# A change to a kernel

A Trainium2 kernel in raw Bass. Each change is traced through the code before it is run; then its result is given, and at the end why.

## The inputs

From the reference program:

~~~python
kernel_name = 'mk_sandwich_d1_jaxref_r8_62fee7'
~~~

The reference program's inputs, by name, type and shape:

~~~text
L0_attn_x: float32 [32, 256, 128]
L0_attn_Wq: float32 [128, 1024]
L0_attn_Wk: float32 [128, 1024]
L0_attn_Wv: float32 [128, 1024]
L0_attn_Wo: float32 [1024, 128]
L0_attn_Wf: float32 [128, 16]
L0_attn_bf: float32 [16]
L0_attn_Wg: float32 [128, 1024]
L0_attn_qnw: float32 [1024]
L0_attn_knw: float32 [1024]
L0_attn_onw: float32 [64]
L0_attn_kconv_w: float32 [1024, 4]
L0_attn_vconv_w: float32 [1024, 4]
L0_ffn_n1_w: float32 [128]
L0_ffn_n2_w: float32 [128]
L0_ffn_wq: float32 [128, 128]
L0_ffn_wk: float32 [128, 128]
L0_ffn_wv: float32 [128, 128]
L0_ffn_wo: float32 [128, 128]
L0_ffn_qn_w: float32 [8]
L0_ffn_kn_w: float32 [8]
L0_ffn_gate_w: float32 [4, 128]
L0_ffn_e0_up: float32 [256, 128]
L0_ffn_e0_down: float32 [128, 256]
L0_ffn_e1_w1: float32 [256, 128]
L0_ffn_e1_w2: float32 [256, 128]
L0_ffn_e1_down: float32 [128, 256]
L0_ffn_e2_l1: float32 [256, 128]
L0_ffn_e2_l2: float32 [256, 256]
L0_ffn_e2_l3: float32 [256, 256]
L0_ffn_e2_l4: float32 [128, 256]
L0_ffn_e3_down: float32 [128, 128]
L0_ffn_e3_up: float32 [256, 128]
L0_ffn_e3_out: float32 [128, 256]
~~~

## The kernel

This version passes the check below. Parts that the changes do not touch are left out, as marked.

~~~python
from contextlib import ExitStack
import numpy as np
import concourse.bass as bass
from concourse import mybir
F32 = mybir.dt.float32
F16 = mybir.dt.float16
I32 = mybir.dt.int32
BF16 = mybir.dt.bfloat16
ALU = mybir.AluOpType
ACT = mybir.ActivationFunctionType
X = mybir.AxisListType.X
P = 128
D = 128
T = 256
TT = T // P
H, DH = 16, 64
C = H * DH
CT = C // P
TAPS = 4
HB, DB = 16, 8
SLOT = 32
NE = 4
HID = 256
MUTE = 32
PAIRS = H // 2
HALF = 512
# ... lines 27 to 30 left out
ROOT_SEED = float(0x5F3759DF)
ROOT_ROUNDS = 3
SERIES = [1.0 / (2 * k + 1) for k in range(8, 0, -1)]
# ... lines 34 to 45 stand in the diff
        self.name, self.reg, self.offset = name, reg, offset
    def scaled(self, per, const):
        return const if self.reg is None else self.reg * per + const
    def of(self, signal, n):
        return self.scaled(signal.per, self.offset[signal.block] * signal.per + n)
class Signal:
    def __init__(self, sem, block, per):
        self.sem, self.block, self.per = sem, block, per
# ... lines 54 to 59 left out
        before = sum(len(self.order[seg]) for seg in ("first", "second"))
# ... lines 61 to 63 left out
        self.step = both // size
# ... lines 65 to 67 left out
def build(nc, x_in, w, out):
    NB = x_in.shape[0]
    rounds = NB - 3
    with ExitStack() as ctx:
        def sb(name, shape, dt=F32):
            return ctx.enter_context(nc.sbuf_tensor(name, shape, dt))
        def psum(name, shape, dt=F32):
# ... lines 75 to 87 left out
        before = sb("before", [P, TT, NE, NE])
        mhalf = sb("mhalf", [P, TT])
        eps = {n: sb(f"eps_{n}", [P, TT]) for n in ("ln", "z", "xf")}
# ... lines 91 to 97 stand in the diff
        wo_a = sb("wo_a", [P, 2, CT, D], F16)
        wqkv = sb("wqkv", [P, 2, 3 * D], F16)
        wo_b = sb("wo_b", [P, D])
        gate_w = sb("gate_wT", [P, 2, NE], F16)
        up0, up1, up2, l1 = (sb(n, [P, 2, HID], F16) for n in ("e0_upT", "e1_w1T", "e1_w2T", "e2_l1T"))
        l2, l3 = (sb(n, [P, 2, 2, HID], F16) for n in ("e2_l2T", "e2_l3T"))
        e3d = sb("e3_downT", [P, 2, D], F16)
# ... lines 105 to 114 left out
        ks, qs, gs = tokens(region(0)), tokens(region(1)), tokens(region(2))
        ksq, qsq = tokens(o_sb[:].rearrange("p t h d -> p (t h d)")[:, 0:TT * C]), tokens(region(3))
# ... lines 117 to 119 left out
        qT, kT = pair(region(4)), pair(region(5))
        y, osq, yT = ks, qs, kT
# ... lines 122 to 134 left out
        c_dram = nc.dram_tensor("c_scratch", (2, H, 3, T), BF16, kind="Internal").ap()
# ... lines 136 to 153 left out
        gelu32 = [flow_b[:, 2 * i:2 * i + 2].rearrange("p a n -> p (a n)") for i in range(2)]
        wo_raw = flow_b[:].rearrange("p a (b d) -> p (a b) d", d=D)
        hT = sb("hT", [P, 2, T], F16)
        tanh_b = sb("tanh_b", [P, 2 * T])
# ... lines 158 to 168 left out
        aT = sb("aT", [P, T])
# ... lines 170 to 173 left out
        xfT = sb("xfT", [P, 2, T], F16)
        lg, ls, ex, pr, sel, top = (sb(f"g{i}", [P, TT, NE]) for i in range(6))
        mx, es, er, tsum, trec = (sb(f"gs{i}", [P, TT]) for i in range(5))
        gt, ge, cnt = (sb(f"gg{i}", [P, TT, NE, NE]) for i in range(3))
        rank = sb("rank", [P, TT, NE])
        wts = sb("wts", [P, TT, NE])
        h0, h1, h2a, h2b, h3b = (sb(f"hid{i}", [P, 2, 2, T], F16) for i in range(5))
        h2c = h2a
        h3a = sb("h3a", [P, 2, 1, T], F16)
# ... lines 183 to 205 left out
        q_squared = signal("q_squared", "A", 4)
        k_squared = signal("k_squared", "A", 4)
# ... lines 208 to 216 left out
        o_summed = signal("o_summed", "A", 2)
        o_scale = signal("o_scale", "A", 12)
        o_normed = signal("o_normed", "A", TT)
        y_ready = signal("y_ready", "A", TT)
# ... lines 221 to 223 left out
        hi_a = signal("hi_a", "A", 12)
# ... lines 225 to 232 left out
        hid_hi = signal("hid_hi", "B", 7)
        hid_lo = signal("hid_lo", "B", 7)
# ... lines 235 to 254 left out
        route_cmp = signal("route_cmp", "B", 4)
# ... lines 256 to 267 left out
        work_freed = [sem(f"work_freed{i}") for i in range(2)]
# ... lines 269 to 275 left out
        def used(seg, name):
            slot, before_it = work.place(seg, name)
            return work_freed[slot], before_it + 1
        def wait_used(eng, seg, names):
            latest = {}
            for name in names:
                latest[work.place(seg, name)[0]] = name
            for name in latest.values():
                eng.wait_ge(*used(seg, name))
# ... lines 285 to 287 left out
        def run(engine, *stages):
            def play(seg):
                for block, stage in stages:
                    if block in seg.offset:
                        stage(seg)
            play(Segment("first", None, {"X": 0}))
            play(Segment("second", None, {"X": 1, "A": 0}))
            play(Segment("third", None, {"X": 2, "A": 1, "B": 0}))
            with engine.Fori(1, rounds + 1) as i:
                play(Segment("loop", i, {"X": 2, "A": 1, "B": 0}))
            play(Segment("end", None, {"A": NB - 1, "B": NB - 2}))
            play(Segment("last", None, {"B": NB - 1}))
# ... lines 300 to 302 left out
        fold = tanh_a[:].rearrange("p a c -> p (a c)")
# ... lines 304 to 336 left out
            return ap.rearrange("(o n) -> o n", o=1)
        setup_loads = (
# ... lines 339 to 345 stand in the diff
               (onw2[DH:P, :], w["onw"].rearrange("(p o) -> p o", o=1)),
               (wo_raw[:], w["Wo"].rearrange("(c p) d -> p c d", p=P))]
            + [(ap if rows % P == 0 else ap[0:rows], w[name].rearrange("(r p) c -> p r c", p=min(P, rows)))
               for name, rows, cols, ap in sources])
        loads_total = 16 * len(setup_loads)
        @block.sync
        def _(sp):
            for dst, src in setup_loads:
                sp.dma_start(dst, src, allow_slow_non_contiguous=True).then_inc(s_load, 16)
# ... lines 355 to 368 left out
            def move_cum(seg):
# ... lines 370 to 373 left out
                if "A" in seg.offset:
                    sp.wait_ge(*multiplied(seg, f"A{PAIRS - 1}"))
                else:
                    sp.wait_ge(s_init, 1)
                src = c_dram[0].rearrange("h p t -> p h t")
                sp.dma_start(dec_q[0:3], src).then_inc(decay_loaded.sem, 16)
                sp.dma_start(dec_k[3:6], src).then_inc(decay_loaded.sem, 16)
            def store(seg):
                b = batch(seg, "B")
                sp.wait_ge(out_ready.sem, seg.of(out_ready, 1))
# ... lines 384 to 390 stand in the diff
            def step(ins):
                steps[0] += 1
                ins.then_inc(pool_init, 1)
                pool.wait_ge(pool_init, steps[0])
            step(pool.memset(ident[:], 1.0))
            step(pool.affine_select(out=ident[:], in_=ident[:], compare_op=ALU.is_equal, fill=0.0, base=0,
# ... lines 397 to 420 left out
            pool.memset(vs[:, :, :, DH], 1.0).then_inc(s_init, 1)
# ... lines 422 to 424 left out
            def rsqrt(seg, done, n, dst, src, name, tmp):
                cols = src.shape[-1]
                pool.tensor_tensor(tmp, src, eps[name][:, 0:cols], ALU.add).then_inc(done.sem, 1)
                pool.wait_ge(done.sem, seg.of(done, n))
                pool.tensor_tensor(dst, tmp, mhalf[:, 0:cols], ALU.pow).then_inc(done.sem, 1)
# ... lines 430 to 447 stand in the diff
            def square_o(seg, half):
                hh = slice(half * 8, half * 8 + 8)
                if half == 0:
                    pool.wait_ge(*used(seg, "qT3"))
                pool.wait_ge(o_copied.sem, seg.of(o_copied, 4 * half + 4))
                num = o_sb[:, :, hh, 0:DH]
                pool.tensor_tensor(osq.rearrange("p t (h d) -> p t h d", d=DH)[:, :, hh, :], num, num, ALU.mult)\
                    .then_inc(o_squared.sem, 1)
            def norm_o(seg):
# ... lines 457 to 487 left out
            def square_x2(seg):
# ... lines 489 to 492 left out
                rsqrt(seg, x2_rms, 1, rs_f[:], ss_f[:], "xf", t_f[:])
            def route(seg):
                pool.wait_ge(route_max.sem, seg.of(route_max, 2))
                pool.tensor_tensor(ls[:], lg[:], mx[:].unsqueeze(2).broadcast_to([P, TT, NE]),
                                   ALU.subtract).then_inc(route_shift.sem, 1)
                pool.wait_ge(route_cmp.sem, seg.of(route_cmp, 2))
                pool.tensor_tensor(ge[:], ge[:], before[:], ALU.mult).then_inc(route_cmp.sem, 1)
                pool.wait_ge(route_cmp.sem, seg.of(route_cmp, 3))
                pool.tensor_tensor(cnt[:], gt[:], ge[:], ALU.add).then_inc(route_cmp.sem, 1)
# ... lines 502 to 510 stand in the diff
            def filled(seg, name):
                bank, slot, n = work_of(seg, name)
                act.wait_ge(work_filled[slot], n + 1)
                return bank, slot
            tanh_units = [f"{m}{t}{half}" for t in range(TT) for m in "kvg" for half in range(2)]
            def copy_xT(seg):
                bank, _ = filled(seg, "xT")
                act.activation(xh[:, TAPS - 1:], bank[:, 0:T], ACT.Copy).then_inc(xh_ready.sem, 1)
            def gate(seg):
                act.wait_ge(gate_abs.sem, seg.of(gate_abs, 3))
                act.activation(fe[:], fneg[:], ACT.Exp).then_inc(gate_exp.sem, 1)
            def projected(seg, t):
                n = 6 * t
                for m in "kvqg":
                    for half in range(2):
# ... lines 526 to 543 stand in the diff
                    act.wait_ge(scores_ready[slot], n + 1)
                    act.wait_ge(probs_used[slot], n)
                    act.activation(probs[slot][:], score_banks[slot][:, :, 0:3 * P], ACT.Exp)\
                       .then_inc(probs_ready[slot], 1)
            def copy_outT_a(seg, p):
                act.wait_ge(*multiplied(seg, f"A{p}"))
                act.activation(outT_a, out_banks[0][0:DH + 1, :], ACT.Copy).then_inc(outT_a_ready.sem, 1)
            def attention_a(seg, steps):
                for p in steps:
                    if p < PAIRS:
                        exps(seg, "A", [p])
                    if p >= 1:
                        copy_outT_a(seg, p - 1)
            def copy_outT_b(seg, half):
                act.wait_ge(*multiplied(seg, f"B{4 * half + 3}"))
                act.activation(outT_b[:, 2 * half:2 * half + 2, :].rearrange("p g t -> p (g t)"), out_banks[half][:],
                               ACT.Copy).then_inc(outT_b_ready.sem, 1)
            def keep(seg):
                act.wait_ge(out_stored.sem, seg.of(out_stored, 0))
                act.wait_ge(x1_ready.sem, seg.scaled(1, seg.offset["B"] + 1))
# ... lines 564 to 580 left out
            def copy_pads(seg):
                for name, dst in (("qpT", qTb), ("kpT", kTb)):
                    bank, slot = filled(seg, name)
                    act.activation(dst[:].rearrange("p j t -> p (j t)"), bank[:].bitcast(F16), ACT.Copy)\
                       .then_inc(work_freed[slot], 1)
            def copy_aT(seg):
                bank, slot = filled(seg, "aT")
                act.activation(aT[:], bank[:, 0:T], ACT.Copy).then_inc(work_freed[slot], 1)
            def copy_xfT(seg):
                bank, _ = filled(seg, "xfT")
                act.activation(xfT[:, 0], bank[:, 0:T], ACT.Copy).then_inc(xfT_hi.sem, 1)
# ... lines 592 to 628 stand in the diff
            steps = [0]
            def step(ins):
                steps[0] += 1
                ins.then_inc(dve_init, 1)
                dve.wait_ge(dve_init, steps[0])
# ... lines 634 to 640 stand in the diff
                    taps = stage_conv[m].rearrange("p (c j) -> p c j", j=TAPS)[:, :, j]
                    step(dve.tensor_tensor(fold, stage_proj[m], taps, ALU.mult))
                    split(fold, proj[m][:, 0, j, :], proj[m][:, 1, j, :])
            for m in "qg":
# ... lines 645 to 667 left out
            def filled(seg, name):
                bank, slot, n = work_of(seg, name)
                dve.wait_ge(work_filled[slot], n + 1)
                return bank, slot
# ... lines 672 to 734 left out
            def split_cum(seg):
# ... lines 736 to 740 left out
                dve.tensor_tensor(c_res[:], cum, c_parts[:, 0, :], ALU.subtract).then_inc(work_freed[slot], 1)
                dve.wait_ge(work_freed[slot], work_of(seg, "cum")[2] + 1)
                dve.tensor_copy(c_parts[:, 1, :], c_res[:]).then_inc(cum_split.sem, 1)
                dve.wait_ge(cum_split.sem, seg.of(cum_split, 2))
                dve.tensor_tensor(c_res[:], c_res[:], c_parts[:, 1, :], ALU.subtract).then_inc(cum_split.sem, 1)
                dve.wait_ge(cum_split.sem, seg.of(cum_split, 3))
                dve.tensor_copy(c_parts[:, 2, :], c_res[:]).then_inc(cum_split.sem, 2)
            def by_head(ap):
                return ap.rearrange("p (h d) -> p h d", d=DH)
            def projected(seg, t, kinds):
                for m in kinds:
# ... lines 752 to 762 stand in the diff
                        dst = {"k": ks[:, t, lo:lo + HALF], "g": gs[:, t, lo:lo + HALF],
                               "v": vs[:, t, hh, 0:DH]}[m]
                        if m == "v":
                            th, src = by_head(th), by_head(src)
                        dve.scalar_tensor_tensor(out=dst, in0=th, scalar=1.0, in1=src, op0=ALU.add,
                                                 op1=ALU.mult).then_inc(work_freed[slot], 1)
            def sum_qk(seg, t, m):
                for half in range(2):
                    lo, hh = half * HALF, slice(half * 8, half * 8 + 8)
                    squared, src, at_row = {"k": (k_squared, ksq, 0), "q": (q_squared, qsq, 1)}[m]
                    dve.wait_ge(squared.sem, seg.of(squared, 2 * t + half + 1))
                    dve.tensor_reduce(ss_qk[:, at_row, t, hh], by_head(src[:, t, lo:lo + HALF]), X, ALU.add)\
                       .then_inc((k_summed, q_summed)[at_row].sem, 1)
            def root_qk(seg):
                for n, (summed, eps_of) in enumerate(((k_summed, 4 * DH * EPS_A), (q_summed, DH * EPS_A))):
                    dve.wait_ge(summed.sem, seg.of(summed, 4))
# ... lines 779 to 791 stand in the diff
                    src = out_banks[1][:, 0:4 * (DH + 1)].rearrange("p (t h d) -> p t (h d)", t=TT, h=2)
                    dst = o_sb[:, :, 2 * p:2 * p + 2, :].rearrange("p t h d -> p t (h d)")
                    dve.tensor_copy(dst, src).then_inc(o_copied.sem, 1)
            def sum_o(seg, half):
                hh = slice(half * 8, half * 8 + 8)
                dve.wait_ge(o_squared.sem, seg.of(o_squared, half + 1))
                for_heads = osq.rearrange("p t (h d) -> p t h d", d=DH)[:, :, hh, :]
                dve.tensor_reduce(sso[:, :, hh], for_heads, X, ALU.add).then_inc(o_summed.sem, 1)
            def root_o(seg):
                den = o_sb[:, :, :, DH]
                dve.wait_ge(o_copied.sem, seg.of(o_copied, PAIRS))
# ... lines 803 to 818 left out
                dve.wait_ge(x1_copied.sem, seg.scaled(1, seg.offset["A"]))
# ... lines 820 to 827 left out
                dve.wait_ge(x1_ready.sem, seg.scaled(1, seg.offset["B"] + 1))
# ... lines 829 to 898 left out
            def route_weights(seg):
                dve.wait_ge(route_exp.sem, seg.of(route_exp, 1))
                dve.tensor_reduce(es[:], ex[:], X, ALU.add).then_inc(route_dve.sem, 1)
# ... lines 902 to 907 left out
                pj = pr[:].unsqueeze(2).broadcast_to([P, TT, NE, NE])
                pi = pr[:].unsqueeze(3).broadcast_to([P, TT, NE, NE])
                dve.tensor_tensor(gt[:], pj, pi, ALU.is_gt).then_inc(route_cmp.sem, 1)
                dve.tensor_tensor(ge[:], pj, pi, ALU.is_equal).then_inc(route_cmp.sem, 1)
                dve.wait_ge(route_cmp.sem, seg.of(route_cmp, 4))
                dve.tensor_reduce(rank[:], cnt[:], X, ALU.add).then_inc(route_dve.sem, 1)
                dve.wait_ge(route_dve.sem, seg.of(route_dve, 4))
                dve.scalar_tensor_tensor(out=top[:], in0=rank[:], scalar=1.5, in1=pr[:], op0=ALU.is_lt,
                                         op1=ALU.mult).then_inc(route_sel.sem, 1)
                dve.wait_ge(route_sel.sem, seg.of(route_sel, 1))
                dve.tensor_reduce(tsum[:], top[:], X, ALU.add).then_inc(route_dve.sem, 1)
                dve.wait_ge(route_dve.sem, seg.of(route_dve, 5))
                dve.tensor_scalar(trec[:], tsum[:], 1e-8, None, ALU.add).then_inc(route_recip.sem, 1)
                dve.wait_ge(route_recip.sem, seg.of(route_recip, 1))
                dve.reciprocal(tsum[:], trec[:]).then_inc(route_recip.sem, 1)
# ... lines 923 to 939 stand in the diff
                                         op1=ALU.mult).then_inc(work_freed[slot], 1)
# ... lines 941 to 953 stand in the diff
                    bank, slot = filled(seg, f"down{t}")
                    for e in range(NE):
                        acc = x2[:, t, MUTE:]
                        dve.scalar_tensor_tensor(out=acc, in0=bank[:, e * P:e * P + D - MUTE],
                                                 scalar=wts[:, t, e:e + 1], in1=acc, op0=ALU.mult,
                                                 op1=ALU.add)\
                           .then_inc(mixed.sem if e < NE - 1 else work_freed[slot], 1)
                        if e < NE - 1:
                            dve.wait_ge(mixed.sem, seg.of(mixed, t * (NE - 1) + e + 1))
                    dve.wait_ge(*used(seg, f"down{t}"))
# ... lines 964 to 966 left out
                for t in range(TT):
                    dve.tensor_scalar(ex_out[:, t, :], x2[:, t, :], mv_f[:, t, 0:1], rs_x[:, t:t + 1],
                                      ALU.subtract, ALU.mult).then_inc(f_norm.sem, 1)
# ... lines 970 to 989 stand in the diff
            pe.wait_ge(s_const, 1)
            for n, (srcs, _, _) in enumerate(groups):
# ... lines 992 to 994 left out
                for _, rows, cols, src in srcs:
                    for c in range(cols // P):
                        for r in range(-(-rows // P)):
                            m = min(P, rows)
                            last = pe.transpose(bank[:, at_col:at_col + m], src[0:m, r, c * P:(c + 1) * P],
# ... lines 1000 to 1011 left out
            def turn(seg, name, src):
                bank, full = take(seg, name)
                for t in range(TT):
                    last = pe.transpose(bank[:, t * P:(t + 1) * P], src[:, t], ident[:])
                last.then_inc(full, 1)
# ... lines 1017 to 1035 left out
            def project(seg, t):
                for m in "kvqg":
                    for half in range(2):
                        bank, full = take(seg, f"{m}{t}{half}")
                        lo = half * HALF
                        taps = list(range(TAPS)) if m in "kv" else [0]
                        three(bank[:], x_cols(t, 0 if m in "kv" else TAPS - 1),
                              lambda b, j: proj[m][:, b, j, lo:lo + HALF], taps).then_inc(full, 1)
            PARTS = ((0, 0), (1, 0), (0, 1))
            def cumulate(seg):
                bank, full = take(seg, "cum")
# ... lines 1047 to 1054 stand in the diff
                            c = 2 * u + i
# ... lines 1056 to 1067 stand in the diff
                pe.wait_ge(probs_ready[slot], n)
                for i in range(2):
                    head, rows = 2 * p + i, slice(i * DH, (i + 1) * DH)
                    for cols, s, toks in BLOCKS:
                        dst = score_banks[slot][:, i, cols]
# ... lines 1073 to 1076 left out
                        for a, b in PARTS:
                            last = pe.matmul(dst, kT[a][rows, p, keys], qT[b][rows, p, toks], start=False,
# ... lines 1079 to 1092 left out
            def turn_values(seg, p):
# ... lines 1094 to 1096 left out
                bank = out_banks[1][:, 0:4 * (DH + 1)].rearrange("p (t h d) -> p t h d", t=TT, h=2)
                for t in range(TT):
                    for i in range(2):
                        last = pe.transpose(bank[:, t, i, :], outT_a[:, i * T + t * P:i * T + (t + 1) * P],
                                            ident[0:DH + 1, 0:DH + 1])
                last.then_inc(o_turned.sem, 1)
# ... lines 1103 to 1119 stand in the diff
                    for c in range(CT):
                        for a, b in PARTS:
                            last = pe.matmul(bank[:, t * D:(t + 1) * D], yT[a][:, c, t * P:(t + 1) * P],
                                             wo_a[:, b, c, :], start=c == 0 and (a, b) == PARTS[0],
                                             stop=c == CT - 1 and (a, b) == PARTS[-1])
                last.then_inc(full, 1)
            def qkv_b(seg):
# ... lines 1127 to 1161 left out
                    pe.wait_ge(o_copied.sem, seg.scaled(PAIRS, PAIRS * (seg.offset["B"] + 1)))
# ... lines 1163 to 1176 left out
            def attention_b(seg, steps):
                if steps[0] == 0:
                    wait_used(pe, seg, ["qpT", "kpT"])
                for p in steps:
                    if p < PAIRS:
                        scores_b(seg, p)
                    if p >= 1:
                        values_b(seg, p - 1)
# ... lines 1185 to 1193 left out
            def layer(seg, name, weights, inputs, cols=HID):
                bank, full = take(seg, name)
                steps = [(k, a, b) for k in range(len(weights)) for a, b in PARTS]
                for m in range(cols // P):
                    for k, a, b in steps:
                        last = pe.matmul(bank[:, m * T:(m + 1) * T], weights[k][a][:, m * P:(m + 1) * P],
                                         inputs[k][b], start=(k, a, b) == steps[0], stop=(k, a, b) == steps[-1])
                last.then_inc(full, 1)
            def flat_pair(wt):
# ... lines 1203 to 1208 stand in the diff
            def experts(seg):
                bank, full = take(seg, "route")
                pe.wait_ge(*used(seg, "xfT"))
                for t in range(TT):
                    for a, b in PARTS:
                        last = pe.matmul(bank[:, t * NE:(t + 1) * NE], xfT[:, a, t * P:(t + 1) * P], gate_w[:, b],
# ... lines 1215 to 1232 stand in the diff
                    for e, hid in enumerate((h0, h1, h2c, h3b)):
                        for k, a, b in steps:
                            last = pe.matmul(bank[:, e * P:e * P + D - MUTE], hid[:, a, k, t * P:(t + 1) * P],
# ... lines 1236 to 1249 stand in the diff
def kernel(**inputs):
    import numpy as _np
# ... lines 1252 to 1267 left out
~~~

## The check

Each version is built for the chip and then run in the instruction-level simulator with its race detector on. The run must end, and the outputs must be finite and agree with the reference within bounds. A version can fail by a data race, a semaphore race, a deadlock, NaN or inf, wrong values, a read of memory that it has not written, or a refusal by the build. The simulator fills memory that was never written with NaN and refuses most reads of bytes that still belong to an earlier tile.

## Change 1, to the kernel above

~~~diff
--- before.py
+++ after.py
@@ -34,12 +34,12 @@
 WORK = ([("A", f"{m}0{h}") for m in "kvqg" for h in range(2)]
         + [("B", "hT"), ("B", "qkv0"), ("B", "qkv1")]
         + [("A", f"{m}1{h}") for m in "kvqg" for h in range(2)]
-        + [("B", "qpT"), ("B", "kpT"), ("X", "xT"), ("X", "gate_logits")]
+        + [("X", "xT"), ("B", "qpT"), ("B", "kpT"), ("X", "gate_logits")]
         + [("A", f"kT{u}") for u in range(4)] + [("B", "oB0"), ("B", "oB1")]
-        + [("A", f"qT{u}") for u in range(4)]
-        + [("B", "aT"), ("B", "wo0"), ("B", "wo1"), ("X", "cum"), ("B", "xfT")]
-        + [("B", n) for n in ("route", "e0", "e1a", "e1b", "e2a", "e3a", "e2b", "e3b", "e2c", "down0", "down1")]
-        + [("A", f"yT{u}") for u in range(4)] + [("A", "attn_out")])
+        + [("A", "qT0"), ("A", "qT1"), ("B", "aT"), ("A", "qT2"), ("A", "qT3")]
+        + [("B", "wo0"), ("B", "wo1"), ("X", "cum"), ("B", "xfT")]
+        + [("B", n) for n in ("route", "e2a", "e3a", "e0", "e2b", "e1a", "e1b", "e3b")]
+        + [("A", f"yT{u}") for u in range(4)] + [("B", "e2c"), ("A", "attn_out"), ("B", "down0"), ("B", "down1")])
 ATTENTION = [("B", f"B{p}") for p in range(PAIRS)] + [("A", f"A{p}") for p in range(PAIRS)]
 class Segment:
     def __init__(self, name, reg, offset):
@@ -91,7 +91,8 @@
         eps_value = {"ln": LN_EPS, "z": EPS_B, "xf": D * EPS_B}
         mark = sb("mark", [P, 1])
         bf_rows = sb("bf_rows", [P, H])
-        w_row = sb("w_row", [P, C])
+        w_col = sb("w_col", [P, CT])
+        kn_col = sb("kn_col", [P, CT])
         w8 = sb("w8", [P, HB, DB])
         proj = {m: sb(f"w_{m}", [P, 2, TAPS if m in "kv" else 1, C], F16) for m in "kvqg"}
         wf = sb("wf", [P, 2, H], F16)
@@ -339,7 +340,7 @@
             [(stage_proj[m], w[f"W{m}"]) for m in "kvqg"]
             + [(stage_conv[m], w[f"{m}conv_w"].rearrange("(o c) j -> o (c j)", o=1).partition_broadcast(P)) for m in "kv"]
             + [(wf_raw[:], w["Wf"]), (bf_rows[:], w["bf"].partition_broadcast(P)),
-               (w_row[:], w["qnw"].partition_broadcast(P)), (fold, w["knw"].partition_broadcast(P)),
+               (w_col[:], w["qnw"].rearrange("(c p) -> p c", p=P)), (kn_col[:], w["knw"].rearrange("(c p) -> p c", p=P)),
                (q8[:], w["qn_w"].partition_broadcast(P)), (k8[:], w["kn_w"].partition_broadcast(P)),
                (n1[:], w["n1_w"].rearrange("(p o) -> p o", o=1)), (n2[:], w["n2_w"].rearrange("(p o) -> p o", o=1)),
                (onw2[0:DH, :], w["onw"].rearrange("(p o) -> p o", o=1)),
@@ -384,7 +385,7 @@
                 sp.dma_start(tokens_of(out, b), x1_keep[:]).then_inc(out_stored.sem, 16)
             run(sp, ("X", load_x), ("A", load_residual), ("X", move_cum), ("B", store))
             sp.wait_ge(out_stored.sem, 16 * NB)
-        LO_OF = [0, 1, 3, 4, 5, 6]
+        LO_PARTS = ("e2a", "e3a", "e0", "e2b", "e3b", "e1", "e2c")
         @block.gpsimd
         def _(pool):
             steps = [0]
@@ -430,18 +431,18 @@
             def rstd_a(seg):
                 pool.wait_ge(a_stats.sem, seg.of(a_stats, 4))
                 rsqrt(seg, a_rstd, 1, rs_a[:], mv_a[:, :, 1], "ln", t_a[:])
-            def square_k(seg, t):
+            def square(seg, t, m):
+                src, dst, done = {"k": (ks, ksq, k_squared), "q": (qs, qsq, q_squared)}[m]
                 for half in range(2):
                     lo = half * HALF
-                    pool.wait_ge(*used(seg, f"k{t}{half}"))
-                    pool.tensor_tensor(ksq[:, t, lo:lo + HALF], ks[:, t, lo:lo + HALF], ks[:, t, lo:lo + HALF],
-                                       ALU.mult).then_inc(k_squared.sem, 1)
+                    pool.wait_ge(*used(seg, f"{m}{t}{half}"))
+                    pool.tensor_tensor(dst[:, t, lo:lo + HALF], src[:, t, lo:lo + HALF], src[:, t, lo:lo + HALF],
+                                       ALU.mult).then_inc(done.sem, 1)
             def heads(ap):
                 return ap.rearrange("p t (h d) -> p (t h) d", d=DH)
             def spread(ap, n):
                 return ap.rearrange("p t h -> p (t h)").unsqueeze(2).broadcast_to([P, TT * H, n])
             def norm_qk(seg):
-                wait_used(pool, seg, [f"q1{half}" for half in range(2)])
                 pool.wait_ge(qk_scale.sem, seg.of(qk_scale, 12))
                 pool.tensor_tensor(heads(ks), heads(ks), spread(r_qk[:, 0], DH), ALU.mult).then_inc(k_normed.sem, 1)
                 pool.tensor_tensor(heads(qs), heads(qs), spread(r_qk[:, 1], DH), ALU.mult).then_inc(q_normed.sem, 1)
@@ -495,16 +496,14 @@
                 pool.wait_ge(route_max.sem, seg.of(route_max, 2))
                 pool.tensor_tensor(ls[:], lg[:], mx[:].unsqueeze(2).broadcast_to([P, TT, NE]),
                                    ALU.subtract).then_inc(route_shift.sem, 1)
-                pool.wait_ge(route_cmp.sem, seg.of(route_cmp, 2))
-                pool.tensor_tensor(ge[:], ge[:], before[:], ALU.mult).then_inc(route_cmp.sem, 1)
-                pool.wait_ge(route_cmp.sem, seg.of(route_cmp, 3))
-                pool.tensor_tensor(cnt[:], gt[:], ge[:], ALU.add).then_inc(route_cmp.sem, 1)
             def rstd_f(seg):
                 pool.wait_ge(f_stats.sem, seg.of(f_stats, 4))
                 rsqrt(seg, f_rstd, 1, rs_x[:], mv_f[:, :, 1], "ln", t_x[:])
-            run(pool, ("B", rstd_b), ("A", lambda s: square_k(s, 0)), ("B", norm_b), ("A", lambda s: square_k(s, 1)),
-                ("X", rstd_a), ("A", norm_qk), ("A", lambda s: square_o(s, 0)), ("B", square_x2), ("B", route),
-                ("A", lambda s: square_o(s, 1)), ("A", norm_o), ("B", rstd_f), ("A", rstd_o))
+            run(pool, ("B", rstd_b), ("A", lambda s: square(s, 0, "k")), ("X", rstd_a),
+                ("A", lambda s: square(s, 0, "q")), ("B", norm_b), ("A", lambda s: square(s, 1, "k")),
+                ("A", lambda s: square(s, 1, "q")), ("A", norm_qk), ("B", square_x2),
+                ("A", lambda s: square_o(s, 0)), ("B", route), ("A", lambda s: square_o(s, 1)), ("A", norm_o),
+                ("A", rstd_o), ("B", rstd_f))
         @block.scalar
         def _(act):
             act.wait_ge(s_init, 1)
@@ -526,18 +525,27 @@
                         bank, slot = filled(seg, f"{m}{t}{half}")
                         lo = half * HALF
                         if m == "q":
-                            act.activation(qsq[:, t, lo:lo + HALF], bank[:], ACT.Square).then_inc(q_squared.sem, 1)
+                            if t == 0 and half == 0:
+                                act.wait_ge(o_summed.sem, seg.of(o_summed, 0))
+                            act.activation(qs[:, t, lo:lo + HALF], bank[:], ACT.Copy).then_inc(work_freed[slot], 1)
                         else:
                             if n >= 2:
                                 act.wait_ge(*used(seg, tanh_units[n - 2]))
                             act.activation(tanh_a[:, n % 2, :], bank[:], ACT.Tanh, scale=0.5)\
                                .then_inc(tanh_a_ready.sem, 1)
                             n += 1
-            def turned(seg, name, dst):
-                for u in range(4):
+            def turned(seg, name, dst, units):
+                for u in units:
                     bank, slot = filled(seg, f"{name}{u}")
-                    act.activation(dst[0][:, 2 * u:2 * u + 2, :].rearrange("p c t -> p (c t)"), bank[:], ACT.Copy)\
-                       .then_inc(hi_a.sem, 1)
+                    if name != "qT":
+                        act.activation(dst[0][:, 2 * u:2 * u + 2, :].rearrange("p c t -> p (c t)"), bank[:], ACT.Copy)\
+                           .then_inc(hi_a.sem, 1)
+                        continue
+                    for i in range(2):
+                        c = 2 * u + i
+                        last = act.activation(dst[0][:, c, :], bank[:, i * T:(i + 1) * T], ACT.Copy,
+                                              scale=w_col[:, c:c + 1])
+                    last.then_inc(hi_a.sem, 1)
             def exps(seg, block, pairs):
                 for p in pairs:
                     slot, n = pair_ring.place(seg, f"{block}{p}")
@@ -592,37 +600,40 @@
             def route(seg):
                 act.wait_ge(route_shift.sem, seg.of(route_shift, 1))
                 act.activation(ex[:], ls[:], ACT.Exp).then_inc(route_exp.sem, 1)
+            gelus = ("e2a", "e3a", "e0", "e2b", "e3b", "e2c")
+            def gelu(seg, name, dst):
+                n, cols = gelus.index(name), dst.shape[2] * T
+                bank, slot = filled(seg, name)
+                if n >= 2:
+                    act.wait_ge(hid_lo.sem, seg.of(hid_lo, LO_PARTS.index(gelus[n - 2]) + 1))
+                act.activation(gelu32[n % 2][:, 0:cols], bank[:, 0:cols], ACT.Gelu).then_inc(hid_hi.sem, 1)
+                act.activation(dst[:, 0].rearrange("p c t -> p (c t)"), bank[:, 0:cols], ACT.Gelu)\
+                   .then_inc(work_freed[slot], 1)
             def experts(seg):
-                n = [0]
-                def gelu(name, dst):
-                    cols = dst.shape[2] * T
-                    bank, slot = filled(seg, name)
-                    if n[0] >= 2:
-                        act.wait_ge(hid_lo.sem, seg.of(hid_lo, LO_OF[n[0] - 2] + 1))
-                    act.activation(gelu32[n[0] % 2][:, 0:cols], bank[:, 0:cols], ACT.Gelu).then_inc(hid_hi.sem, 1)
-                    act.activation(dst[:, 0].rearrange("p c t -> p (c t)"), bank[:, 0:cols], ACT.Gelu)\
-                       .then_inc(work_freed[slot], 1)
-                    n[0] += 1
-                gelu("e0", h0)
+                gelu(seg, "e2a", h2a)
+                gelu(seg, "e3a", h3a)
+                gelu(seg, "e0", h0)
+                gelu(seg, "e2b", h2b)
                 bank, slot = filled(seg, "e1a")
                 act.activation(tanh_b[:], bank[:], ACT.Tanh, scale=0.5).then_inc(tanh_b_ready.sem, 1)
-                gelu("e2a", h2a)
+                gelu(seg, "e3b", h3b)
                 act.wait_ge(*used(seg, "e1b"))
                 act.activation(h1[:, 0].rearrange("p c t -> p (c t)"), tanh_b[:], ACT.Copy).then_inc(hid_hi.sem, 1)
-                gelu("e3a", h3a)
-                gelu("e2b", h2b)
-                gelu("e3b", h3b)
-                gelu("e2c", h2c)
+            def turn(name, dst, *units):
+                return "A", lambda s: turned(s, name, dst, units)
+            def attend_b(*pairs):
+                return "B", lambda s: exps(s, "B", pairs)
+            def attend_a(*steps):
+                return "A", lambda s: attention_a(s, steps)
             run(act, ("A", lambda s: projected(s, 0)), ("B", keep), ("B", copy_hT), ("B", copy_qkv),
-                ("A", lambda s: projected(s, 1)), ("B", copy_pads), ("X", copy_xT),
-                ("B", lambda s: exps(s, "B", range(0, 4))), ("X", gate), ("B", lambda s: exps(s, "B", range(4, 6))),
-                ("B", lambda s: copy_outT_b(s, 0)), ("B", lambda s: exps(s, "B", range(6, 8))),
+                ("A", lambda s: projected(s, 1)), ("X", copy_xT), ("B", copy_pads), attend_b(0, 1), ("X", gate),
+                attend_b(2, 3), turn("kT", kT, 0), attend_b(4), turn("kT", kT, 1), attend_b(5),
+                ("B", lambda s: copy_outT_b(s, 0)), turn("kT", kT, 2), attend_b(6), turn("kT", kT, 3), attend_b(7),
                 ("B", lambda s: copy_outT_b(s, 1)),
-                ("A", lambda s: turned(s, "kT", kT)), ("A", lambda s: turned(s, "qT", qT)),
-                ("A", lambda s: attention_a(s, range(0, 2))), ("B", copy_aT),
-                ("A", lambda s: attention_a(s, range(2, 6))), ("B", copy_xfT),
-                ("A", lambda s: attention_a(s, range(6, PAIRS + 1))),
-                ("B", route), ("B", experts), ("A", lambda s: turned(s, "yT", yT)))
+                turn("qT", qT, 0), attend_a(0), turn("qT", qT, 1), attend_a(1), ("B", copy_aT),
+                turn("qT", qT, 2), attend_a(2), turn("qT", qT, 3), attend_a(3, 4, 5), ("B", copy_xfT),
+                attend_a(6, 7, 8), ("B", route), ("B", experts), turn("yT", yT, 0, 1, 2, 3),
+                ("B", lambda s: gelu(s, "e2c", h2c)))
         @block.vector
         def _(dve):
             dve.wait_ge(s_load, loads_total)
@@ -634,7 +645,7 @@
             def split(src, hi, lo):
                 step(dve.tensor_copy(hi, src))
                 step(dve.tensor_tensor(lo, src, hi, ALU.subtract))
-            step(dve.scalar_tensor_tensor(out=w_row[:], in0=w_row[:], scalar=float(DH) * DH ** -0.5, in1=fold,
+            step(dve.scalar_tensor_tensor(out=w_col[:], in0=w_col[:], scalar=float(DH) * DH ** -0.5, in1=kn_col[:],
                                           op0=ALU.mult, op1=ALU.mult))
             for m in "kv":
                 for j in range(TAPS):
@@ -752,11 +763,6 @@
                     for half in range(2):
                         lo, hh = half * HALF, slice(half * 8, half * 8 + 8)
                         bank, slot = filled(seg, f"{m}{t}{half}")
-                        if m == "q":
-                            dve.wait_ge(q_squared.sem, seg.of(q_squared, 2 * t + half + 1))
-                            dve.tensor_tensor(qs[:, t, lo:lo + HALF], bank[:], w_row[:, lo:lo + HALF], ALU.mult)\
-                               .then_inc(work_freed[slot], 1)
-                            continue
                         n = 6 * t + 2 * "kvg".index(m) + half
                         dve.wait_ge(tanh_a_ready.sem, seg.of(tanh_a_ready, n + 1))
                         th, src = tanh_a[:, n % 2, :], bank[:]
@@ -779,13 +785,21 @@
                     dve.tensor_scalar(v_qk[:, n], ss_qk[:, n], eps_of, None, ALU.add).then_inc(qk_scale.sem, 1)
                 flat = [ap[:].rearrange("p a t h -> p (a t h)") for ap in (r_qk, v_qk, a_qk, y_qk)]
                 root(seg, qk_scale, 2, *flat)
-            def split_turned(seg, name, dst):
+            def split_turned(seg, name, dst, units):
                 first = {"kT": 0, "qT": 4, "yT": 8}[name]
-                for u in range(4):
+                for u in units:
                     bank, slot = filled(seg, f"{name}{u}")
                     dve.wait_ge(hi_a.sem, seg.of(hi_a, first + u + 1))
-                    hi, lo = (part[:, 2 * u:2 * u + 2, :].rearrange("p c t -> p (c t)") for part in dst)
-                    dve.tensor_tensor(lo, bank[:], hi, ALU.subtract).then_inc(work_freed[slot], 1)
+                    if name != "qT":
+                        hi, lo = (part[:, 2 * u:2 * u + 2, :].rearrange("p c t -> p (c t)") for part in dst)
+                        dve.tensor_tensor(lo, bank[:], hi, ALU.subtract).then_inc(work_freed[slot], 1)
+                        continue
+                    for i in range(2):
+                        c = 2 * u + i
+                        last = dve.scalar_tensor_tensor(out=dst[1][:, c, :], in0=bank[:, i * T:(i + 1) * T],
+                                                        scalar=w_col[:, c:c + 1], in1=dst[0][:, c, :],
+                                                        op0=ALU.mult, op1=ALU.subtract)
+                    last.then_inc(work_freed[slot], 1)
             def copy_o(seg, pairs):
                 for p in pairs:
                     dve.wait_ge(o_turned.sem, seg.of(o_turned, p + 1))
@@ -909,6 +923,10 @@
                 pi = pr[:].unsqueeze(3).broadcast_to([P, TT, NE, NE])
                 dve.tensor_tensor(gt[:], pj, pi, ALU.is_gt).then_inc(route_cmp.sem, 1)
                 dve.tensor_tensor(ge[:], pj, pi, ALU.is_equal).then_inc(route_cmp.sem, 1)
+                dve.wait_ge(route_cmp.sem, seg.of(route_cmp, 2))
+                dve.tensor_tensor(ge[:], ge[:], before[:], ALU.mult).then_inc(route_cmp.sem, 1)
+                dve.wait_ge(route_cmp.sem, seg.of(route_cmp, 3))
+                dve.tensor_tensor(cnt[:], gt[:], ge[:], ALU.add).then_inc(route_cmp.sem, 1)
                 dve.wait_ge(route_cmp.sem, seg.of(route_cmp, 4))
                 dve.tensor_reduce(rank[:], cnt[:], X, ALU.add).then_inc(route_dve.sem, 1)
                 dve.wait_ge(route_dve.sem, seg.of(route_dve, 4))
@@ -923,17 +941,15 @@
                 dve.wait_ge(route_recip.sem, seg.of(route_recip, 2))
                 dve.tensor_tensor(wts[:], top[:], tsum[:].unsqueeze(2).broadcast_to([P, TT, NE]), ALU.mult)\
                    .then_inc(wts_ready.sem, 1)
-            def experts(seg):
-                gelus = [0]
-                def lo_part(dst, src, hi_ready):
-                    cols = dst.shape[2] * T
-                    dve.wait_ge(*hi_ready)
-                    dve.tensor_tensor(dst[:, 1].rearrange("p c t -> p (c t)"), src[:, 0:cols],
-                                      dst[:, 0].rearrange("p c t -> p (c t)"), ALU.subtract).then_inc(hid_lo.sem, 1)
-                def gelu_lo(name, dst):
-                    lo_part(dst, gelu32[gelus[0] % 2], used(seg, name))
-                    gelus[0] += 1
-                gelu_lo("e0", h0)
+            def lo_part(seg, dst, src, hi_ready):
+                cols = dst.shape[2] * T
+                dve.wait_ge(*hi_ready)
+                dve.tensor_tensor(dst[:, 1].rearrange("p c t -> p (c t)"), src[:, 0:cols],
+                                  dst[:, 0].rearrange("p c t -> p (c t)"), ALU.subtract).then_inc(hid_lo.sem, 1)
+            gelus = ("e2a", "e3a", "e0", "e2b", "e3b", "e2c")
+            def gelu_lo(name, dst):
+                return "B", lambda s: lo_part(s, dst, gelu32[gelus.index(name) % 2], used(s, name))
+            def swiglu(seg):
                 bank, slot = filled(seg, "e1a")
                 dve.wait_ge(tanh_b_ready.sem, seg.of(tanh_b_ready, 1))
                 dve.scalar_tensor_tensor(out=tanh_b[:], in0=tanh_b[:], scalar=1.0, in1=bank[:], op0=ALU.add,
@@ -941,13 +957,9 @@
                 bank, slot = filled(seg, "e1b")
                 dve.wait_ge(*used(seg, "e1a"))
                 dve.tensor_tensor(tanh_b[:], tanh_b[:], bank[:], ALU.mult).then_inc(work_freed[slot], 1)
+            def swiglu_lo(seg):
                 dve.wait_ge(*used(seg, "e1b"))
-                gelu_lo("e2a", h2a)
-                lo_part(h1, tanh_b, (hid_hi.sem, seg.of(hid_hi, 3)))
-                gelu_lo("e3a", h3a)
-                gelu_lo("e2b", h2b)
-                gelu_lo("e3b", h3b)
-                gelu_lo("e2c", h2c)
+                lo_part(seg, h1, tanh_b, (hid_hi.sem, seg.of(hid_hi, 6)))
             def mix(seg):
                 dve.wait_ge(wts_ready.sem, seg.of(wts_ready, 1))
                 for t in range(TT):
@@ -970,20 +982,24 @@
                 dve.wait_ge(f_norm.sem, seg.of(f_norm, TT))
                 dve.wait_ge(x1_copied.sem, seg.of(x1_copied, 1))
                 dve.tensor_tensor(x1_keep[:], ex_out[:], x1_keep[:], ALU.add).then_inc(out_ready.sem, 1)
-            run(dve, ("B", stats_of_b), ("A", lambda s: projected(s, 0, "k")), ("B", layernorm_b),
-                ("A", lambda s: projected(s, 0, "vqg")), ("B", split_hT), ("A", lambda s: sum_qk(s, 0, "k")),
-                ("A", lambda s: sum_qk(s, 0, "q")), ("X", stats_x), ("A", lambda s: projected(s, 1, "k")),
-                ("B", root_b), ("A", lambda s: projected(s, 1, "v")), ("A", lambda s: sum_qk(s, 1, "k")),
-                ("B", pads), ("A", lambda s: projected(s, 1, "qg")), ("A", lambda s: sum_qk(s, 1, "q")),
-                ("A", root_qk), ("X", layernorm_x), ("X", split_xT), ("X", gates), ("X", gates_log),
-                ("A", lambda s: split_turned(s, "kT", kT)), ("B", outputs_b),
-                ("A", lambda s: split_turned(s, "qT", qT)),
-                ("A", lambda s: copy_o(s, range(0, 2))), ("B", residual_b),
-                ("X", split_cum), ("A", lambda s: copy_o(s, range(2, 4))), ("B", normalize_b),
-                ("B", split_xfT), ("A", lambda s: copy_o(s, range(4, 6))), ("A", lambda s: sum_o(s, 0)),
-                ("A", lambda s: copy_o(s, range(6, 8))), ("B", route), ("B", route_weights),
-                ("A", lambda s: sum_o(s, 1)), ("A", root_o), ("B", experts), ("A", gate_o), ("B", mix),
-                ("A", lambda s: split_turned(s, "yT", yT)), ("A", layernorm_o))
+            def turn(name, dst, *units):
+                return "A", lambda s: split_turned(s, name, dst, units)
+            def copy(*pairs):
+                return "A", lambda s: copy_o(s, pairs)
+            run(dve, ("B", stats_of_b), ("A", lambda s: projected(s, 0, "k")), ("B", layernorm_b), ("X", stats_x),
+                ("A", lambda s: projected(s, 0, "vg")), ("B", split_hT), ("X", layernorm_x),
+                ("A", lambda s: sum_qk(s, 0, "k")), ("A", lambda s: sum_qk(s, 0, "q")),
+                ("A", lambda s: projected(s, 1, "k")), ("B", root_b), ("A", lambda s: projected(s, 1, "v")),
+                ("A", lambda s: sum_qk(s, 1, "k")), ("B", pads), ("A", lambda s: projected(s, 1, "g")),
+                ("X", split_xT), ("A", lambda s: sum_qk(s, 1, "q")), ("A", root_qk), ("X", gates), ("X", gates_log),
+                turn("kT", kT, 0, 1, 2, 3), ("B", outputs_b),
+                turn("qT", qT, 0, 1, 2), copy(0), turn("qT", qT, 3), copy(1), ("B", residual_b),
+                ("X", split_cum), copy(2), ("B", normalize_b), copy(3), ("B", split_xfT), copy(4),
+                ("A", lambda s: sum_o(s, 0)), copy(5, 6, 7), ("B", route),
+                gelu_lo("e2a", h2a), gelu_lo("e3a", h3a), gelu_lo("e0", h0),
+                ("A", lambda s: sum_o(s, 1)), ("A", root_o), gelu_lo("e2b", h2b), ("B", swiglu), gelu_lo("e3b", h3b),
+                ("B", swiglu_lo), ("A", gate_o), turn("yT", yT, 0, 1, 2, 3), gelu_lo("e2c", h2c),
+                ("B", route_weights), ("A", layernorm_o), ("B", mix))
         @block.tensor
         def _(pe):
             pe.wait_ge(s_load, loads_total)
@@ -1047,8 +1063,8 @@
                 pe.wait_ge(gate_log.sem, seg.of(gate_log, gate_log.per))
                 pe.matmul(bank[0:H, 0:T], fl[:, 0, :], tri[:], start=True, stop=False)
                 pe.matmul(bank[0:H, P:T], fl[:, 1, :], tri[:, 0:P], start=False, stop=True).then_inc(full, 1)
-            def turn_heads(seg, name, src):
-                for u in range(4):
+            def turn_heads(seg, name, src, units):
+                for u in units:
                     bank, full = take(seg, f"{name}{u}")
                     for i in range(2):
                         for t in range(TT):
@@ -1056,12 +1072,12 @@
                             last = pe.transpose(bank[:, i * T + t * P:i * T + (t + 1) * P],
                                                 src[:, t, c * P:(c + 1) * P], ident[:])
                     last.then_inc(full, 1)
-            def turn_k(seg):
+            def turn_k(seg, units):
                 pe.wait_ge(k_normed.sem, seg.of(k_normed, 1))
-                turn_heads(seg, "kT", ks)
-            def turn_q(seg):
+                turn_heads(seg, "kT", ks, units)
+            def turn_q(seg, units):
                 pe.wait_ge(q_normed.sem, seg.of(q_normed, 1))
-                turn_heads(seg, "qT", qs)
+                turn_heads(seg, "qT", qs, units)
             BLOCKS = ((slice(0, T), 0, slice(0, T)), (slice(T, T + P), 1, slice(P, T)))
             def scores_a(seg, p):
                 slot, n = pair_ring.place(seg, f"A{p}")
@@ -1103,17 +1119,19 @@
             def attention_a(seg, steps):
                 if steps[0] == 0:
                     pe.wait_ge(decay_loaded.sem, seg.scaled(32, 32 * (seg.offset["A"] + 1)))
-                    wait_used(pe, seg, [f"{m}T{u}" for m in "kq" for u in range(4)])
                 for p in steps:
                     if p < PAIRS:
+                        if p % 2 == 0:
+                            wait_used(pe, seg, [f"{m}T{p // 2}" for m in "kq"])
                         scores_a(seg, p)
                     if p >= 2:
                         turn_values(seg, p - 2)
                     if 1 <= p <= PAIRS:
                         values_a(seg, p - 1)
+            def turn_y(seg):
+                pe.wait_ge(y_ready.sem, seg.of(y_ready, TT))
+                turn_heads(seg, "yT", y, range(4))
             def output_a(seg):
-                pe.wait_ge(y_ready.sem, seg.of(y_ready, TT))
-                turn_heads(seg, "yT", y)
                 bank, full = take(seg, "attn_out")
                 wait_used(pe, seg, [f"yT{u}" for u in range(4)])
                 for t in range(TT):
@@ -1203,6 +1221,8 @@
                 return [[wt[:, 0], wt[:, 1]]]
             def tiled_pair(wt):
                 return [[wt[:, a, k] for a in range(2)] for k in range(wt.shape[2])]
+            def wait_lo(seg, name):
+                pe.wait_ge(hid_lo.sem, seg.of(hid_lo, LO_PARTS.index(name) + 1))
             def turn_xf(seg):
                 pe.wait_ge(xf_ready.sem, seg.of(xf_ready, TT))
                 turn(seg, "xfT", xf)
@@ -1215,18 +1235,20 @@
                                          start=(a, b) == PARTS[0], stop=(a, b) == PARTS[-1])
                 last.then_inc(full, 1)
                 x_pair = flat_pair(xfT)
+                layer(seg, "e2a", flat_pair(l1), x_pair)
+                layer(seg, "e3a", flat_pair(e3d), x_pair, P)
                 layer(seg, "e0", flat_pair(up0), x_pair)
+                wait_lo(seg, "e2a")
+                layer(seg, "e2b", tiled_pair(l2), tiled_pair(h2a))
                 layer(seg, "e1a", flat_pair(up1), x_pair)
                 layer(seg, "e1b", flat_pair(up2), x_pair)
-                layer(seg, "e2a", flat_pair(l1), x_pair)
-                layer(seg, "e3a", flat_pair(e3d), x_pair, P)
-                pe.wait_ge(hid_lo.sem, seg.of(hid_lo, 2))
-                layer(seg, "e2b", tiled_pair(l2), tiled_pair(h2a))
-                pe.wait_ge(hid_lo.sem, seg.of(hid_lo, 4))
+                wait_lo(seg, "e3a")
                 layer(seg, "e3b", flat_pair(e3u), tiled_pair(h3a))
-                pe.wait_ge(hid_lo.sem, seg.of(hid_lo, 5))
+            def experts_third(seg):
+                wait_lo(seg, "e2b")
                 layer(seg, "e2c", tiled_pair(l3), tiled_pair(h2b))
-                pe.wait_ge(hid_lo.sem, seg.of(hid_lo, 7))
+            def experts_down(seg):
+                wait_lo(seg, "e2c")
                 steps = [(k, a, b) for k in range(2) for a, b in PARTS]
                 for t in range(TT):
                     bank, full = take(seg, f"down{t}")
@@ -1236,14 +1258,21 @@
                                              downs[e][:, b, k, MUTE:], start=(k, a, b) == steps[0],
                                              stop=(k, a, b) == steps[-1])
                     last.then_inc(full, 1)
-            run(pe, ("A", lambda s: project(s, 0)), ("B", qkv_b), ("A", lambda s: project(s, 1)), ("B", turn_pads),
-                ("X", turn_x), ("B", lambda s: attention_b(s, range(0, 4))), ("X", gate_logits),
-                ("B", lambda s: attention_b(s, range(4, PAIRS + 1))), ("A", turn_k), ("B", turn_values_b),
-                ("A", turn_q),
-                ("A", lambda s: attention_a(s, range(0, 2))), ("B", turn_out),
-                ("A", lambda s: attention_a(s, range(2, 4))), ("B", output_b), ("X", cumulate),
-                ("A", lambda s: attention_a(s, range(4, 6))), ("B", turn_xf),
-                ("A", lambda s: attention_a(s, range(6, PAIRS + 2))), ("B", experts), ("A", output_a))
+            def k_unit(*units):
+                return "A", lambda s: turn_k(s, units)
+            def q_unit(*units):
+                return "A", lambda s: turn_q(s, units)
+            def attend_a(*steps):
+                return "A", lambda s: attention_a(s, steps)
+            def attend_b(*steps):
+                return "B", lambda s: attention_b(s, steps)
+            run(pe, ("A", lambda s: project(s, 0)), ("B", qkv_b), ("A", lambda s: project(s, 1)), ("X", turn_x),
+                ("B", turn_pads), ("X", gate_logits), attend_b(0, 1, 2, 3), k_unit(0), attend_b(4), k_unit(1),
+                attend_b(5), k_unit(2), attend_b(6), k_unit(3), attend_b(7, 8), ("B", turn_values_b),
+                q_unit(0), attend_a(0), q_unit(1), attend_a(1), ("B", turn_out), q_unit(2), attend_a(2), q_unit(3),
+                attend_a(3), ("B", output_b), ("X", cumulate), attend_a(4, 5), ("B", turn_xf),
+                attend_a(6, 7, 8, 9), ("B", experts), ("A", turn_y), ("B", experts_third), ("A", output_a),
+                ("B", experts_down))
 _NAMES = ["x", "Wq", "Wk", "Wv", "Wo", "Wf", "bf", "Wg", "qnw", "knw", "onw", "kconv_w", "vconv_w"]
 _FFN = ["n1_w", "n2_w", "wq", "wk", "wv", "wo", "qn_w", "kn_w", "gate_w", "e0_up", "e0_down", "e1_w1", "e1_w2",
         "e1_down", "e2_l1", "e2_l2", "e2_l3", "e2_l4", "e3_down", "e3_up", "e3_out"]
~~~

### Trace

1. The diff, in order.
 - `WORK`: xT moves ahead of qpT and kpT; aT goes between qT1 and qT2; the expert units are reordered; e2c, attn_out, down0, down1 end the list.
 - `w_row` [P, C] becomes `w_col` and `kn_col` [P, CT]; two loads change.
 - `LO_OF` becomes `LO_PARTS`.
 - Pool: `square` handles k and q; `norm_qk` loses its `q1` wait; `route` loses two operations; the stage order changes.
 - ACT: q is copied into `qs`; `turned` takes units and scales qT; the gelus and the stage list are reordered.
 - DVE: the q branch goes; `split_turned` takes units; `route_weights` gains two operations; `experts` is split up; stages are reordered.
 - PE: turns by unit, per-pair waits in `attention_a`, `wait_lo`, split output stages, a new order.

2. Does the work order match PE's takes? The list held 8+3+8+4+4+2+4+5+11+4+1 = 54 units and now holds 8+3+8+4+4+2+5+4+8+4+4 = 54. Per block, X still has xT, gate_logits and cum. PE's stages give xT, qpT and kpT, gate_logits, kT0..3, oB0 and oB1, qT0, qT1, aT, qT2, qT3, wo0, wo1, cum, xfT, route, e2a, e3a, e0, e2b, e1a, e1b, e3b, yT0..3, e2c, attn_out, down0, down1. That is the list, unit for unit.

3. Is `w_col` the right weight? Load `"(c p) -> p c"` puts channel c*128+p at [p, c]. `turn_heads` transposes `src[:, t, c * P:(c + 1) * P]`, so partition p of chunk c is that channel. ACT writes `bank * w_col[:, c:c + 1]` and DVE writes `bank*w - hi`, so the low part pairs with the same product. Formerly the squares came from the unweighted bank; `qs` is now unweighted when squared, so the RMS is unchanged, and the weight commutes with the per-head factor. Values agree.

4. Are the new operands legal and written? In the DVE instruction one tensor comes from PSUM and one from SBUF, and the scalar is [P, 1]; the Trainium skill's VectorE page allows such scalars, and its ScalarE page lists scale as a per-partition operand. `kn_col` is loaded before DVE passes `loads_total`. ACT reads `w_col` only after qT0 is filled, which follows `q_normed`, `qk_scale` and DVE's stepped setup write. SBUF shrinks: 4096 bytes go, two [P, 8] fp32 arrays come.

5. Only the second half-write of qT increments `hi_a`. Could DVE see half 0 unfinished? The ACT queue is strict FIFO per the skill's PSUM page, though FIFO start alone is not a statement about completion. In the kernel above, DVE reads `gelu32` after waiting only on the following activation's `work_freed`, so the same dependence is relied upon there. Both halves also use one bank, and DVE enters it only after `hi_a`. Residual risk is small.

6. Does ACT overwrite `qs` while it is `osq`? The new line is `act.wait_ge(o_summed.sem, seg.of(o_summed, 0))`. At A index 0 this is 0; at A index 1 it is 2, both `sum_o` halves of the previous batch. Both reads follow Pool's squares. Later q units are behind it on ACT. The body of `norm_o` stands in left-out lines.

7. `norm_qk` lost `q1`. Pool's own `square(1, "q")` waits on `used` of q10 and q11 just before, and q00 and q01 earlier. `q_squared` gets 1, 2 from t=0 and 3, 4 from t=1; `sum_qk` waits 2t+half+1. The removed wait is replaced. Pool's next `qsq` write follows `qk_scale`, hence the old reads.

8. Do the early stages deadlock? Pool: rstd_b, k0 squares, rstd_a, q0 squares, norm_b, k1. DVE: k0, layernorm_b, stats_x, v and g, split_hT, layernorm_x, sums of t=0, k1, root_b. rstd_a depends on stats_x, issued before v/g; q0 depends on ACT and on DVE's v. root_b precedes `sum_qk(1, k)`, so a norm_b waiting for root_b lets k1 proceed. The buffer that layernorm_x fills is left out; nothing printed places it in a live region.

9. Attention interleave. kT0 needs kpT's slot, freed by ACT `copy_pads`; kT1 needs gate_logits, freed in DVE before its kT stages. PE at B4 multiplies B3, which ACT's `copy_outT_b(0)` awaits after pair 5. In A, p=0 waits on kT0 and qT0, p=2 on unit 1, p=6 on unit 3; pair p reads chunk p, in unit p//2, so odd p is covered. DVE does qT0..2 before `copy(0)`: PE reaches qT2 before turn_values(0) at p=2, and turn_values(1) at p=3 comes after `copy(0)` and qT3 in both orders. `copy(3)` needs p=5; xfT follows it on PE, and `split_xfT` follows on DVE. No cycle.

10. Experts. `hid_lo`: e2a 1, e3a 2, e0 3, e2b 4, e3b 5, e1 6, e2c 7, the same as DVE's stages. `gelu32` slots: e0 (n=2) waits 1, e2b waits 2, e3b waits 3, e2c (n=5, slot 1) waits 4, each the last reader of that slot. `hid_hi`: e2a, e3a, e0, e2b, e3b, then h1 as the 6th, matching `seg.of(hid_hi, 6)`. Could e2c overwrite h2a early, since `h2c = h2a`? Its bank fills after PE has done e2b, the reader.

11. The tail. PE: e3b, yT, e2c, attn_out, downs. e3b needs e1a's slot, freed at the start of swiglu, before DVE awaits e3b. yT precedes e2c on ACT, DVE and PE. down1 needs attn_out's slot; layernorm_o precedes mix on DVE, and Pool runs rstd_o before rstd_f, so that chain also opens. Had rstd_f stayed first, Pool would block on mix.

12. Moved route operations: DVE issues gt 1, ge 2, waits 2, multiplies 3, waits 3, adds 4, waits 4. `before` comes from Pool's setup, which precedes Pool's later increments that DVE has consumed. `wts_ready` is before mix. Next-batch ACT writes of `ex` follow DVE's next route through `route_max` and Pool.

13. Weighing. No printed line yields a certain fault. The riskiest new access is ACT's copy into `qs`, closed by its `o_summed` wait; the rest of the risk is aliasing in left-out lines and the earlier layernorm_x. The forecast is that the version passes.

Verdict before the run: it passes the check (chance of passing: 79 in 100).

### Result

The version passed the check.

## Why change 1 passed

A near version deadlocked:

~~~text
DeadlockException: Deadlock detected!
simulate(): machine quiescent with 27 timeline(s) still parked — deadlock:
  core 0 I-118: parked on SemWait { wait: SyncWait { sync_type: semaphore, id: 180, ant_name: Some("out_ready"), wait_mode: sem_ge_imm, wait_value: Some(1), wait_reg: None }, receive_overhead_ns: 0 }
  core 0 I-2190: parked on SemWait { wait: SyncWait { sync_type: semaphore, id: 130, ant_name: Some("o_squared"), wait_mode: sem_ge_imm, wait_value: Some(4), wait_reg: None }, receive_overhead_ns: 7 }
[cut]
~~~

From that version to this one:

~~~diff
--- before.py
+++ after.py
@@ -497,8 +497,4 @@
                 pool.tensor_tensor(ls[:], lg[:], mx[:].unsqueeze(2).broadcast_to([P, TT, NE]),
                                    ALU.subtract).then_inc(route_shift.sem, 1)
-                pool.wait_ge(route_cmp.sem, seg.of(route_cmp, 2))
-                pool.tensor_tensor(ge[:], ge[:], before[:], ALU.mult).then_inc(route_cmp.sem, 1)
-                pool.wait_ge(route_cmp.sem, seg.of(route_cmp, 3))
-                pool.tensor_tensor(cnt[:], gt[:], ge[:], ALU.add).then_inc(route_cmp.sem, 1)
             def rstd_f(seg):
                 pool.wait_ge(f_stats.sem, seg.of(f_stats, 4))
@@ -928,4 +924,8 @@
                 dve.tensor_tensor(gt[:], pj, pi, ALU.is_gt).then_inc(route_cmp.sem, 1)
                 dve.tensor_tensor(ge[:], pj, pi, ALU.is_equal).then_inc(route_cmp.sem, 1)
+                dve.wait_ge(route_cmp.sem, seg.of(route_cmp, 2))
+                dve.tensor_tensor(ge[:], ge[:], before[:], ALU.mult).then_inc(route_cmp.sem, 1)
+                dve.wait_ge(route_cmp.sem, seg.of(route_cmp, 3))
+                dve.tensor_tensor(cnt[:], gt[:], ge[:], ALU.add).then_inc(route_cmp.sem, 1)
                 dve.wait_ge(route_cmp.sem, seg.of(route_cmp, 4))
                 dve.tensor_reduce(rank[:], cnt[:], X, ALU.add).then_inc(route_dve.sem, 1)
~~~

Moving `("B", route_weights)` behind `("A", lambda s: sum_o(s, 1))` on DVE is the place where the near version breaks. In the starting kernel Pool's `route` also waited for `seg.of(route_cmp, 2)`. There DVE ran `("B", route_weights)` directly after `("B", route)`, ahead of that `sum_o`, so the wait could be met.

The near version keeps the Pool wait with the new DVE order. Pool would stop in `route`, ahead of `square_o(s, 1)`. DVE would stop in `sum_o`, ahead of `route_weights`, the only source of `route_cmp` 1 and 2.

The message fits. With `per` 2 and A index 1, half 1 waits for 2 + 2 = 4, and I-2190 is parked on `o_squared` at 4. I-118, parked on `out_ready` at 1, is the first batch's store, a consequence. The Pool wait is not in the printed part of the message; that half of the pair follows from the printed code, and the lines that differ remove that wait and move its two operations.

In the passing version both operations stand in `route_weights`, between DVE's own waits for 2, 3 and 4. Pool's `route` then waits only for `route_max`, whose increments stand in left-out lines; the pass shows that they do not wait on `square_o(s, 1)`.

The deciding rule comes from the code: each engine's stream stops at an unmet wait, and the two streams need opposite orders.

The trace in hindsight. The forecast was right. 

Step 12 comes nearest to the deciding point, but it checks only the counts 1 to 4, data and reuse. It never says that the old Pool wait would have closed a cycle under the new DVE order. Step 11 finds a cycle of the same kind for `rstd_f` and gives the order that avoids it; its alternative is not run. Step 13 names the `qs` copy as the main risk, while the near version broke on the route order.

Steps 6, 8, 9 and 11 rest partly on left-out lines: `norm_o`, `norm_b`, the freeing of `gate_logits` and `layernorm_o`. The pass settles those doubts for the simulator; for step 5's two ACT writes it settles nothing about the chip.

To carry over. When a stage is moved later on one engine, list the waits on other engines that it feeds, and check that no stage it now follows needs work queued behind one of those waits.
